# A change to a kernel

A Trainium2 kernel in raw Bass. Each change is traced through the code before it is run; then its result is given, and at the end why.

## The inputs

From the reference program:

~~~python
kernel_name = 'mk_conv_attn_hybrid_d2_conv_nchw384_r2_3d1904'
~~~

The reference program's inputs, by name, type and shape:

~~~text
x: float32 [16, 192, 32, 32]
L0_conv_ln_g: float32 [192, 32, 32]
L0_conv_ln_b: float32 [192, 32, 32]
L0_conv_wq_p: float32 [8, 24, 24]
L0_conv_bq_p: float32 [8, 24]
L0_conv_wq_d: float32 [192, 1, 3, 3]
L0_conv_bq_d: float32 [192]
L0_conv_wk_p: float32 [8, 24, 24]
L0_conv_bk_p: float32 [8, 24]
L0_conv_wk_d: float32 [192, 1, 3, 3]
L0_conv_bk_d: float32 [192]
L0_conv_wv_p: float32 [8, 24, 24]
L0_conv_bv_p: float32 [8, 24]
L0_conv_wv_d: float32 [192, 1, 3, 3]
L0_conv_bv_d: float32 [192]
L0_conv_alpha: float32 [8]
L0_conv_w_f: float32 [192, 192]
L0_conv_b_f: float32 [192]
L1_attn_W_qkv: float32 [576, 192]
L1_attn_W_proj: float32 [192, 192]
L1_attn_b_proj: float32 [192]
L1_ffn_gate_w: float32 [192, 4]
L1_ffn_gate_b: float32 [4]
L1_ffn_w1: float32 [4, 192, 768]
L1_ffn_b1: float32 [4, 768]
L1_ffn_w2: float32 [4, 768, 192]
L1_ffn_b2: float32 [4, 192]
~~~

## The kernel

This version passes the check below. Parts that the changes do not touch are left out, as marked.

~~~python
from contextlib import ExitStack
import concourse.bass as bass
from concourse import mybir
F32 = mybir.dt.float32
F32R = mybir.dt.float32r
BF16 = mybir.dt.bfloat16
ALU = mybir.AluOpType
ACT = mybir.ActivationFunctionType
AX = mybir.AxisListType.X
NEG = -3.0e38
P = 128
BANK = 512
def hybrid_block_kernel(nc, x, ln_g, ln_b, conv_w, conv_bias_row, conv_taps, conv_bias, alpha_rows, w_f_t, b_f,
                        w_qkv_a, w_qkv_b, w_proj, w_proj_t, b_proj, gate_w_a, gate_w_b, gate_b, w1_a, w1_b, b1_t,
                        w2, b2, out):
    B, C, SH, SW = x.shape
    N = SH * SW
    NC = N // P
    HALF = C // 2
    NH, HC = conv_w.shape[1], conv_w.shape[0]
    HPH = NH // 2
    CM = conv_w.shape[2]
    PW = SW + 2
    XP = 1160
    SL = SH * PW
    TAPS = [3 * dy + dx for dy in range(3) for dx in range(3)]
    SHIFT = [PW * dy + dx for dy in range(3) for dx in range(3)]
    STACKS = [TAPS[:5], TAPS[5:]]
    KROWS = [(HC + 1) * len(s) for s in STACKS]
    H, D = 6, C // 6
    GROUPS = [[0, 1], [2, 3], [4, 5]]
    SCALE = float(D) ** -0.5
    E = gate_w_a.shape[1]
    HID = w1_a.shape[1] // E
    J = HID // P
    CB = C - P
    QC = N // BANK
    TPC = BANK // P
    NT = QC * E * J
    assert (N, C, CB, QC, HC * NH) == (1024, 192, 64, 2, C) and KROWS[0] <= P
    scratch = nc.dram_tensor("padded_scratch", [C, XP], F32, kind="Internal").ap()
    inside_taps = nc.dram_tensor("inside_taps", [len(TAPS), SL], F32, kind="Internal").ap()
    mask_scratch = nc.dram_tensor("inside_scratch", [XP], F32, kind="Internal").ap()
    with ExitStack() as ctx:
        base = (nc.sbuf_base + 31) // 32 * 32
        place = [0]
        def at(name, shape, dt, offset):
            return nc.alloc_sbuf_tensor_at(name, shape, dt, offset=base + offset)
        def size(shape, dt):
            n = 1
            for s in shape[1:]:
                n *= s
            return (n * (2 if dt == BF16 else 4) + 31) // 32 * 32
        def sb(name, shape, dt=F32):
            t = at(name, shape, dt, place[0])
            place[0] += size(shape, dt)
            return t
        def sb_split(name, shape):
            hi = sb(name + "_hi", shape, F32R)
            src = at(name + "_src", shape, F32, place[0])
            lo = sb(name + "_lo", shape, F32R)
            return hi, lo, src
# ... lines 63 to 87 left out
        before = sb("before", [P, E, E])
# ... lines 89 to 98 left out
        rstd = sb("rstd", [P, 2, NC])
        mx = sb("mx", [P, NC, H])
        mx_far = sb("mx_far", [P, NC, H])
        mneg = [sb(f"mneg{g}", [P, NC, len(hs), 2], F32R) for g, hs in enumerate(GROUPS)]
        gs = sb("gs", [P, NC, E])
        gx = sb("gx", [P, NC, E])
        gcmp = sb("gcmp", [P, NC, E, E])
        geq = sb("geq", [P, NC, E, E])
        gsum = sb("gsum", [P, NC, 4])
        gate = sb("gate", [P, NC, E])
        t_sb = sb("t_sb", [P, NC, C])
        xn_at = place[0]
        xn = sb("xn", [HALF, 2, N])
        v_sb = at("v_sb", [P, NC, C], F32, xn_at)
        R_T = place[0]
        T0 = sb("T0_hi", [P, N], F32R)
        T1 = sb("T1", [P, N], F32R)
        T2 = sb("T2_lo", [P, N], F32R)
        sums1 = sb("sums1", [P, BANK])
        unscaled = [sb(f"unscaled{g}", [P, BANK]) for g in range(2)]
        mrow = [sb("mrow0", [2 * len(GROUPS[0]), N], F32R)]
        mrow += [at(f"mrow{g}", [2 * len(GROUPS[g]), N], F32R, R_T + 4096 * g) for g in (1, 2)]
        R = place[0]
        K = 1024
        ring = [[at(f"ring{s}_{k}", [P, 2, SL], F32, R + s * 17408 + k * 8704) for k in range(2)] for s in range(2)]
        xhat = at("xhat", [P, NC, 2 * P], F32, R)
        QS = at("QS", [P, H, N], F32R, R)
        KS = at("KS", [P, H, N], F32R, R + 24 * K)
        x_sb = at("x_sb", [HALF, 2, N], F32, R + 34 * K)
        qkve = [at(f"qkve{s}", [CM, N], F32, R + 34 * K + 4 * K * s) for s in range(2)]
        xpad = at("xpad", [HALF, 2, XP], F32, R + 34 * K)
        gb_sb = at("gb_sb", [HALF, 2, N], F32, R + 42 * K)
        qkt = at("qkt", [P, NC, 2, C], F32, R + 42 * K)
        QKh = at("QKh", [P, 3, N], F32R, R + 48 * K)
        QKl = at("QKl", [P, 3, N], F32R, R + 60 * K)
        aTa = at("aTa", [P, N], F32, R + 24 * K)
        aTb = at("aTb", [CB, N], F32, R + 28 * K)
        vp = at("vp", [HALF, 2, N], F32, R + 54 * K)
        PT = at("PT", [P, 8, BANK], F32, R + 56 * K)
        g32 = at("g32", [P, 2, BANK], F32, R + 50 * K)
        g_hi = at("g_hi", [P, 2, BANK], F32R, R + 54 * K)
        g_lo = at("g_lo", [P, 2, BANK], F32R, R + 58 * K)
        b2_bc = at("b2_bc", [P, E, C], F32, R + 62 * K)
        outs_a = at("outs_a", [P, QC, BANK], F32, R + 65 * K)
        outs_b = at("outs_b", [CB, QC, BANK], F32, R + 69 * K)
        sums = [at("sums0", [P, BANK], F32, R + 72 * K), sums1]
        w2_src = at("w2_src", [P, E * J, C], F32, R)
        grow = at("grow", [E, QC, BANK], F32, R + 65 * K)
        wp_src = [at(f"wp_src{i}", [P, C], F32, R + 65 * K + 768 * i) for i in range(4)]
        bp_src = at("bp_src", [P, 2], F32, R + 69 * K)
        bp_row = at("bp_row", [P, 2, P], F32, R + 70 * K)
        bpb = at("bpb", [P, C], F32, R + 72 * K)
        wtap = [at(f"wtap{s}", [P, NH, CM], F32, R + 54 * K + 3 * K * s) for s in range(2)]
        inside = at("inside", [1, XP], F32, R + 60 * K)
        ctx.enter_context(nc.sbuf_tensor("whole_map", [P, (R + 75 * K) // 4], F32))
        ps = ctx.enter_context(nc.psum_tensor("ps", [P, 8 * BANK], F32))
        def bank(b, n=1):
            return ps[:, b * BANK:(b + n) * BANK]
        names = []
        def sem(name):
            s = ctx.enter_context(nc.semaphore(name))
            names.append(s)
            return s
        conv_ps, qkT_ps, logit_ps, attnT_ps, mix_ps, y_ps = map(sem, "conv_ps qkT_ps logit_ps attnT_ps mix_ps y_ps".split())
        lnT_ps, qk_ps, v_ps, s_ps, mT_ps, st_ps, p_used, o_ps = map(
            sem, "lnT_ps qk_ps v_ps s_ps mT_ps st_ps p_used o_ps".split())
        gate_ps, gateT_ps, up_ps, down_ps, stat_ps, outT_ps = map(
            sem, "gate_ps gateT_ps up_ps down_ps stat_ps outT_ps".split())
        conv_sb, e_sb, mix_sb, T_hi, qk_hi, v_done, mrow_sb, p_sb, unscaled_sb, grow_sb, gexp_sb, gelu_sb, out_sb = map(
            sem, "conv_sb e_sb mix_sb T_hi qk_hi v_done mrow_sb p_sb unscaled_sb grow_sb gexp_sb gelu_sb out_sb".split())
        chain, qkT_sb, lm_sb, attn_sb, attnT_sb, y_sb, veps, xhat_sb, T_lo, qk_lo, mx_sb, mneg_sb, at_sb, o_sb = map(
            sem, "chain qkT_sb lm_sb attn_sb attnT_sb y_sb veps xhat_sb T_lo qk_lo mx_sb mneg_sb at_sb o_sb".split())
        gsub, lo_sb, t_acc, acc_sb, xstat, img_veps, xg_sb, xn_sb = map(
            sem, "gsub lo_sb t_acc acc_sb xstat img_veps xg_sb xn_sb".split())
        rstd_sb, tb_sb, ks_ones, img_rstd, pad_zero, padded = map(sem, "rstd_sb tb_sb ks_ones img_rstd pad_zero padded".split())
        ring_ld = [sem(f"ring_ld{p}") for p in range(4)]
        v_dma = [sem(f"v_dma{p}") for p in range(2)]
        stack_ld = [sem(f"stack_ld{n}") for n in range(3)]
        STACK_LOADS = [16 * 6, 16 * 6, 16 * 12]
        m_ld = [sem(f"m_ld{g}") for g in range(len(GROUPS))]
        b2_ld, x_ld, g_ld, b_ld, scr_w = map(sem, "b2_ld x_ld g_ld b_ld scr_w".split())
        started = sem("started")
        per_image = range(names[0].num, names[-1].num + 1)
        assert [s.num for s in names] == list(per_image)
        next_image, dram_written = map(sem, "next_image dram_written".split())
        w_ld = {k: sem("w_ld_" + k) for k in "conv small proj gate qkv w1a w1b w2 inside".split()}
        setup_pool, inside_zero, setup_dve, w2_split, setup_pe, setup_ready = map(
            sem, "setup_pool inside_zero setup_dve w2_split setup_pe setup_ready".split())
        RING = 16 * (len(TAPS) + len(STACKS))
        block = ctx.enter_context(nc.Block())
        def load_ring(sp, p):
            for s, taps in enumerate(STACKS):
                dst = ring[p % 2][s]
                for j, tap in enumerate(taps):
                    src = scratch[2 * p * HC:2 * (p + 1) * HC, SHIFT[tap]:SHIFT[tap] + SL]
                    sp.dma_start(dst[HC * j:HC * (j + 1), :, :],
                                 src.rearrange("(h c) l -> c h l", c=HC)).then_inc(ring_ld[p], 16)
                nt = len(taps)
                sp.dma_start(dst[HC * nt:HC * nt + nt, :, :],
                             inside_taps[taps[0]:taps[0] + nt, :].unsqueeze(1).to_broadcast([nt, 2, SL])
                             ).then_inc(ring_ld[p], 16)
        def load_image(sp, i):
            sp.dma_start(x_sb[:, :, :], x[i].rearrange("(h p) a b -> p h (a b)", h=2)).then_inc(x_ld, 16)
            sp.dma_start(gb_sb[:, :, :], ln_g.rearrange("(h p) a b -> p h (a b)", h=2)).then_inc(g_ld, 16)
        def load_shift(sp):
            sp.wait_ge(xg_sb, 2)
            sp.dma_start(gb_sb[:, :, :], ln_b.rearrange("(h p) a b -> p h (a b)", h=2)).then_inc(b_ld, 16)
        def store_padded(sp):
            sp.wait_ge(padded, 2)
            sp.dma_start(scratch.rearrange("(h p) l -> p h l", h=2), xpad[:, :, :]).then_inc(scr_w, 16)
            sp.wait_ge(scr_w, 16)
        def chained(dve):
            count = [0]
            def link(ins):
                count[0] += 1
                ins.then_inc(chain, 1)
                dve.wait_ge(chain, count[0])
            return link
        def image_norm_steps(dve, link):
            v = nc.vector
            def stats(q):
                if q == 0:
                    dve.wait_ge(x_ld, 16)
                ins = v.bn_stats(pstat[:, q, :], x_sb[:, q // 2, BANK * (q % 2):BANK * (q % 2 + 1)])
                if q == 3:
                    link(ins)
            def partition_mean():
                v.bn_aggr(pmv[:, :], pstat[:, :, :]).then_inc(xstat, 1)
            def deviation():
                dve.wait_ge(xstat, 1)
                dve.wait_ge(stat_ps, 1)
                link(v.tensor_copy(img[:, 0:1], bank(stat_bank)[0:HALF, 0:1]))
                link(v.tensor_tensor(img[:, 1:2], pmv[:, 0:1], img[:, 0:1], ALU.subtract))
                link(v.tensor_tensor(img[:, 2:3], img[:, 1:2], img[:, 1:2], ALU.mult))
                v.tensor_tensor(img[:, 3:4], img[:, 2:3], pmv[:, 1:2], ALU.add).then_inc(xstat, 1)
            def variance():
                dve.wait_ge(stat_ps, 2)
                v.tensor_scalar(img[:, 4:5], bank(stat_bank)[0:HALF, 1:2], 1e-5, None, ALU.add).then_inc(img_veps, 1)
            def gain(h):
                if h == 0:
                    dve.wait_ge(g_ld, 16)
                v.scalar_tensor_tensor(out=x_sb[:, h, :], in0=x_sb[:, h, :], scalar=img[:, 0:1],
                                       in1=gb_sb[:, h, :], op0=ALU.subtract, op1=ALU.mult).then_inc(xg_sb, 1)
            def shift(h):
                if h == 0:
                    dve.wait_ge(b_ld, 16)
                    dve.wait_ge(img_rstd, 1)
                    dve.wait_ge(xg_sb, 2)
                v.scalar_tensor_tensor(out=xn[:, h, :], in0=x_sb[:, h, :], scalar=img[:, 5:6], in1=gb_sb[:, h, :],
                                       op0=ALU.mult, op1=ALU.add).then_inc(xn_sb, 1)
            return stats, partition_mean, deviation, variance, gain, shift
        def start_image(eng, i):
            eng.wait_ge(next_image, i + 1)
            eng.sem_inc(started, 1)
        def average_mean(pe):
            pe.wait_ge(xstat, 1)
            nc.tensor.matmul(bank(stat_bank)[0:HALF, 0:1], ones_avg[:, :], pmv[:, 0:1], start=True, stop=True).then_inc(stat_ps, 1)
        def average_var(pe):
            pe.wait_ge(xstat, 2)
            nc.tensor.matmul(bank(stat_bank)[0:HALF, 1:2], ones_avg[:, :], img[:, 3:4], start=True, stop=True).then_inc(stat_ps, 1)
        def image_rstd(pool):
            pool.wait_ge(img_veps, 1)
            nc.gpsimd.tensor_tensor(img[:, 5:6], img[:, 4:5], minus_half[0:HALF, 0:1], ALU.pow).then_inc(img_rstd, 1)
        def pad_image(pool):
            pool.wait_ge(xn_sb, 2)
            nc.gpsimd.memset(xpad[:, :, :], 0.0).then_inc(pad_zero, 1)
            pool.wait_ge(pad_zero, 1)
            for h in range(2):
                inner = xpad[:, h, 0:PW * (SH + 2)].rearrange("p (a b) -> p a b", b=PW)[:, 1:SH + 1, 1:SW + 1]
                nc.gpsimd.tensor_copy(inner, xn[:, h, :].rearrange("p (a b) -> p a b", b=SW)).then_inc(padded, 1)
        STEPS = [(g, c, kb) for g in range(len(GROUPS)) for c in range(QC) for kb in range(TPC * (c + 1))]
        def half_done(g, c):
            return max(s for s, (gg, cc, _) in enumerate(STEPS) if (gg, cc) == (g, c)) + 1
        def query_range(c, kb):
            off = P * (kb - TPC * c) if kb >= TPC * c else 0
            return off, BANK - off
        PIECES = [(h, qc, k0, min(BANK, P * (qc + 1) - k0))
                  for h in range(H) for qc in range(NC) for k0 in range(0, P * (qc + 1), BANK)]
        PG = len(PIECES) // len(GROUPS)
        SG = len(STEPS) // len(GROUPS)
        LEAD = 6
        PIECES_PER_STEP = 2
        def pass1_schedule():
            before_steps = [("scores", n) for n in range(PG + LEAD)]
            before_steps[PG + 2:PG + 2] = [("maxima", 0, half) for half in range(QC)]
            n, g, at_step = PG + LEAD, 1, []
            for _ in STEPS:
                uses = []
                if g < len(GROUPS) and n >= PG * (g + 1):
                    uses += [("maxima", g, half) for half in range(QC)]
                    g += 1
                more = min(PIECES_PER_STEP, len(PIECES) - n)
                uses += [("scores", n + m) for m in range(more)]
                n += more
                at_step.append(uses)
            return before_steps, at_step
        PASS1_BEFORE, PASS1_AT = pass1_schedule()
        SLOTS = PASS1_BEFORE + [use for uses in PASS1_AT for use in uses]
        SLOT_BANK = {use: n % 4 if n < len(PASS1_BEFORE) else n % 2 for n, use in enumerate(SLOTS)}
        QK_ORDER = [(0, 0), (1, 0), (0, 1), (2, 0), (1, 1), (2, 1)]
        V_FIRST = 7
        QK_FIRST = 2
        LAST_GROUP = len(GROUPS) - 1
        AT_GROUP = QC * LAST_GROUP
        OUT_STEP = SG * LAST_GROUP + 9
        def out_bank(k):
            return k % 2 if k < TPC else 6 + k % 2
        OUT0 = 31
        STAT = 13
        BIAS0 = 8
        def acc_bank(idx, tt):
            return 2 + (TPC * idx + tt) % 6
        stat_use = (STAT // J + 1, 0)
        stat_bank = acc_bank(*stat_use)
        out_use = [(OUT0 // J + 1, 0), (OUT0 // J + 1, 1), (QC * E, 0), (QC * E, 1)]
        T_ORDER = []
        for n in range(NT + 2):
            if n >= J and n % J < 2:
                T_ORDER += [("sum", n // J - 1, 2 * (n % J) + tt, part) for part in (0, 1) for tt in (0, 1)]
            if BIAS0 <= n < BIAS0 + NC * E:
                T_ORDER.append(("bias", n - BIAS0))
        def t_count(*op):
            return T_ORDER.index(op) + 1
        @block.sync
        def _(sp):
            load_image(sp, 0)
            sp.dma_start(wp_src[0][0:P, :], w_proj[0:P, :]).then_inc(w_ld["proj"], 16)
            sp.dma_start(wp_src[1][0:CB, :], w_proj[P:C, :]).then_inc(w_ld["proj"], 16)
            sp.dma_start(wp_src[2][0:P, :], w_proj_t[0:P, :]).then_inc(w_ld["proj"], 16)
            sp.dma_start(wp_src[3][0:CB, :], w_proj_t[P:C, :]).then_inc(w_ld["proj"], 16)
            sp.dma_start(bp_src[:, 0:1], b_proj[0:P].rearrange("(p a) -> p a", a=1)).then_inc(w_ld["proj"], 16)
            sp.dma_start(bp_src[0:CB, 1:2], b_proj[P:C].rearrange("(p a) -> p a", a=1)).then_inc(w_ld["proj"], 16)
            sp.dma_start(bpb[:, :], b_proj.partition_broadcast(P)).then_inc(w_ld["proj"], 16)
            sp.dma_start(bf_bc[:, :], b_f.partition_broadcast(P)).then_inc(w_ld["small"], 16)
            sp.dma_start(gb_bc[:, :], gate_b.partition_broadcast(P)).then_inc(w_ld["small"], 16)
            sp.dma_start(b1_sb[:, :], b1_t).then_inc(w_ld["small"], 16)
            sp.dma_start(convb[:, :], conv_bias).then_inc(w_ld["small"], 16)
            sp.dma_start(wf_t[:, :, :], w_f_t.rearrange("(h p) o -> p h o", h=2)).then_inc(w_ld["small"], 16)
            sp.dma_start(ralpha[:, :], alpha_rows).then_inc(w_ld["small"], 16)
            sp.wait_ge(setup_pool, 2)
            sp.dma_start(mask_scratch.rearrange("(a l) -> a l", a=1), inside[:, :]).then_inc(w_ld["inside"], 16)
            sp.wait_ge(w_ld["inside"], 16)
            for tap in TAPS:
                sp.dma_start(inside_taps[tap:tap + 1, :],
                             mask_scratch[SHIFT[tap]:SHIFT[tap] + SL].rearrange("(a l) -> a l", a=1)
                             ).then_inc(dram_written, 16)
            sp.wait_ge(setup_pool, 1)
            for s, taps in enumerate(STACKS):
                nt = len(taps)
                for j, tap in enumerate(taps):
                    sp.dma_start(wconv[s][HC * j:HC * (j + 1), :, :], conv_w).then_inc(w_ld["conv"], 16)
                    sp.dma_start(wtap[s][HC * j:HC * (j + 1), :, :],
                                 conv_taps[tap].partition_broadcast(HC)).then_inc(w_ld["conv"], 16)
                sp.dma_start(wconv[s][HC * nt:HC * nt + nt, :, :],
                             conv_bias_row.partition_broadcast(nt)).then_inc(w_ld["conv"], 16)
                sp.dma_start(wtap[s][HC * nt:HC * nt + nt, :, :],
                             conv_taps[taps[0]:taps[0] + nt]).then_inc(w_ld["conv"], 16)
            sp.dma_start(wga_src[:, :], gate_w_a).then_inc(w_ld["gate"], 16)
            sp.dma_start(wgb_src[:, :], gate_w_b).then_inc(w_ld["gate"], 16)
            sp.dma_start(wqa_src[:, :], w_qkv_a).then_inc(w_ld["qkv"], 16)
            sp.dma_start(wqb_src[:, :], w_qkv_b).then_inc(w_ld["qkv"], 16)
            load_shift(sp)
            sp.dma_start(w1a_src[:, :], w1_a).then_inc(w_ld["w1a"], 16)
            sp.dma_start(w1b_src[:, :], w1_b).then_inc(w_ld["w1b"], 16)
            sp.dma_start(w2_src[:, :, :], w2).then_inc(w_ld["w2"], 16)
            store_padded(sp)
            sp.wait_ge(dram_written, 16 * len(TAPS))
            sp.wait_ge(w2_split, 1)
            for p in range(2):
                load_ring(sp, p)
            for p in range(2):
                sp.wait_ge(ring_ld[p], RING)
            for s in (x_ld, g_ld, b_ld):
                sp.wait_ge(s, 16)
            sp.wait_ge(setup_ready, 4)
            sp.sem_clear(per_image)
            sp.sem_inc(next_image, 1)
            with sp.Fori(0, B) as i:
                for h in range(NH):
                    if h in (2, 4):
                        p = 2 + (h - 2) // 2
                        sp.wait_ge(conv_ps, h)
                        load_ring(sp, p)
                    sp.wait_ge(conv_sb, h + 1)
                    if h == NH - 1:
                        sp.wait_ge(dram_written, i * (32 * QC) + 16 * len(TAPS))
                    sp.dma_start(vp[HC * (h % HPH):HC * (h % HPH + 1), h // HPH, :],
                                 qkve[h % 2][64:64 + HC, :]).then_inc(v_dma[h % 2], 16)
                def load_queries(j, first, end, signal):
                    for r, part in enumerate((QKh, QKl, QKh)):
                        sp.dma_start(QS[D * r:D * (r + 1), 2 * first + j:2 * end:2, :].bitcast(F32),
                                      part[D * j:D * (j + 1), first:end, :].bitcast(F32)).then_inc(signal, 16)
                def load_keys(j, first, end, signal):
                    for r, part in enumerate((QKh, QKh, QKl)):
                        sp.dma_start(KS[D * r:D * (r + 1), 2 * first + j:2 * end:2, :].bitcast(F32),
                                      part[64 + D * j:64 + D * (j + 1), first:end, :].bitcast(F32)).then_inc(signal, 16)
                def load_maxima(g):
                    sp.wait_ge(mrow_sb, QC * (g + 1))
                    for j, h in enumerate(GROUPS[g]):
                        sp.dma_start(QS[96:98, h, :].bitcast(F32), mrow[g][2 * j:2 * j + 2, :].bitcast(F32)
                                     ).then_inc(m_ld[g], 16)
                sp.wait_ge(qk_lo, QK_ORDER.index((0, 1)) + 1)
                for j in range(2):
                    load_queries(j, 0, 1, stack_ld[j])
                    load_keys(j, 0, 1, stack_ld[j])
                sp.wait_ge(qk_lo, 2 * len(GROUPS))
                for j in range(2):
                    load_queries(j, 1, len(GROUPS), stack_ld[2])
                    load_keys(j, 1, len(GROUPS), stack_ld[2])
                load_maxima(0)
                load_maxima(1)
                load_maxima(2)
                sp.wait_ge(o_ps, NC)
                load_image(sp, (i + 1) % B)
                sp.dma_start(b2_bc[:, :, :], b2.partition_broadcast(P)).then_inc(b2_ld, 16)
                load_shift(sp)
                store_padded(sp)
                sp.wait_ge(lnT_ps, 8)
                for p in range(2):
                    sp.wait_ge(ring_ld[p + 2], RING)
                    load_ring(sp, p)
                def store_output(c):
                    o_img = out[i].rearrange("c a b -> c (a b)")
                    sp.dma_start(o_img[0:P, BANK * c:BANK * (c + 1)], outs_a[:, c, :]).then_inc(dram_written, 16)
                    sp.dma_start(o_img[P:C, BANK * c:BANK * (c + 1)], outs_b[:, c, :]).then_inc(dram_written, 16)
                sp.wait_ge(out_sb, 2)
                store_output(0)
                for p in range(2):
                    sp.wait_ge(ring_ld[p], RING)
                for s in (x_ld, g_ld, b_ld, b2_ld):
                    sp.wait_ge(s, 16)
                sp.wait_ge(out_sb, 4)
                sp.sem_clear(per_image)
                sp.sem_inc(next_image, 1)
                store_output(1)
            sp.wait_ge(dram_written, B * 32 * QC + 16 * len(TAPS))
        @block.gpsimd
        def _(pool):
            g = nc.gpsimd
            g.memset(wconv[0][:, :, :], 0.0)
            g.memset(wconv[1][:, :, :], 0.0)
            g.memset(wtap[0][:, :, :], 0.0)
            g.memset(wtap[1][:, :, :], 0.0).then_inc(setup_pool, 1)
            g.memset(inside[:, :], 0.0).then_inc(inside_zero, 1)
            pool.wait_ge(inside_zero, 1)
            g.memset(inside[:, 0:PW * (SH + 2)].rearrange("p (a b) -> p a b", b=PW)[:, 1:SH + 1, 1:SW + 1], 1.0
                     ).then_inc(setup_pool, 1)
            g.memset(minus_half[:, :], -0.5)
            g.memset(ones_avg[:, :], 1.0 / HALF)
            g.memset(ones32[:, :], 1.0)
            g.memset(before[:, :, :], 0.0)
            g.memset(block_mask[:, :], 0.0)
            g.memset(ident[:, :], 0.0)
            g.memset(ident_bf[:, :], 0.0)
            g.memset(keep_q[:, :], 0.0)
            g.memset(keep_k[:, :], 0.0).then_inc(setup_pool, 1)
            pool.wait_ge(setup_pool, 3)
            for m in (ident, ident_bf):
                g.affine_select(out=m[:, :], in_=m[:, :], compare_op=ALU.not_equal, fill=1.0, base=0,
                                pattern=[[-1, P]], channel_multiplier=1)
            g.affine_select(out=keep_q[:, :], in_=keep_q[:, :], compare_op=ALU.is_ge, fill=NEG, base=0,
                            pattern=[[-1, P]], channel_multiplier=1)
            g.affine_select(out=keep_k[:, :], in_=keep_k[:, :], compare_op=ALU.is_ge, fill=NEG, base=0,
                            pattern=[[1, P]], channel_multiplier=-1)
            g.affine_select(out=before[:, :, :], in_=before[:, :, :], compare_op=ALU.is_ge, fill=1.0, base=0,
                            pattern=[[-1, E], [1, E]], channel_multiplier=0)
            bm = block_mask[:, :].rearrange("p (h c) -> p h c", c=HC)
            g.affine_select(out=bm, in_=bm, compare_op=ALU.is_ge, fill=NEG, base=0,
                            pattern=[[-HC, HPH], [0, HC]], channel_multiplier=1).then_inc(setup_pool, 1)
            pool.wait_ge(setup_pool, 4)
            g.affine_select(out=bm, in_=bm, compare_op=ALU.is_ge, fill=NEG, base=HC - 1,
                            pattern=[[HC, HPH], [0, HC]], channel_multiplier=-1).then_inc(setup_pool, 1)
            image_rstd(pool)
            pad_image(pool)
            pool.wait_ge(padded, 2)
            pool.sem_inc(setup_ready, 1)
            with pool.Fori(0, B) as i:
                start_image(pool, i)
                def token_rstd(count):
                    pool.wait_ge(veps, count)
                    ch = slice(TPC * ((count - 1) % 2), TPC * ((count - 1) % 2 + 1))
                    g.tensor_tensor(rstd[:, 1, ch], rstd[:, 0, ch], minus_half[:, 0:TPC], ALU.pow).then_inc(rstd_sb, 1)
                token_rstd(1)
                token_rstd(2)
                pool.wait_ge(xhat_sb, NC)
                g.tensor_tensor(t_sb[:, :, :], t_sb[:, :, :],
                                b2p_bc[:, :].unsqueeze(1).to_broadcast([P, NC, C]), ALU.add).then_inc(tb_sb, 1)
                pool.wait_ge(tb_sb, 1)
                g.memset(KS[96:98, :, :].bitcast(F32), 1.0).then_inc(ks_ones, 1)
                token_rstd(3)
                token_rstd(4)
                image_rstd(pool)
                pad_image(pool)
        @block.vector
        def _(dve):
            v = nc.vector
            link = chained(dve)
            stats, partition_mean, deviation, variance, gain, shift = image_norm_steps(dve, link)
            for q in range(4):
                stats(q)
            partition_mean()
            dve.wait_ge(setup_pool, 5)
# ... lines 501 to 535 left out
            with dve.Fori(0, B) as i:
# ... lines 537 to 539 left out
                def conv_qk(h):
                    dve.wait_ge(qkT_ps, h + 1)
                    src = bank(4 + h % 2).rearrange("p (k j c) -> p k j c", j=2, c=32)[:, :, :, 0:HC]
                    v.tensor_copy(qkt[:, :, :, HC * h:HC * (h + 1)], src).then_inc(qkT_sb, 1)
                def channel_logits(f):
                    dve.wait_ge(logit_ps, f + 1)
                    link(v.scalar_tensor_tensor(out=lm[:, f, :], in0=bank(6 + f)[0:HALF, 0:HALF],
                                                scalar=ralpha[:, f:f + 1], in1=block_mask[:, :],
                                                op0=ALU.mult, op1=ALU.add))
                    v.tensor_reduce(sm[:, f:f + 1], lm[:, f, :], AX, ALU.max, negate=True).then_inc(lm_sb, 1)
                def channel_attention(f):
                    dve.wait_ge(e_sb, f + 1)
                    link(v.reciprocal(sm[:, 4 + f:5 + f], sm[:, 2 + f:3 + f]))
                    v.tensor_scalar(lm[:, f, :], lm[:, f, :], sm[:, 4 + f:5 + f], None, ALU.mult).then_inc(attn_sb, 1)
                    dve.wait_ge(attnT_ps, f + 1)
                    v.tensor_copy(attn_t[:, f, :], bank(6 + f)[0:HALF, P:P + HALF]).then_inc(attnT_sb, 1)
# ... lines 556 to 563 left out
                def token_stats(k, done, count):
                    dve.wait_ge(done, count)
                    ins = v.bn_stats(tstat[:, k, :], t_sb[:, k, :])
                    if k % TPC:
                        v.bn_aggr(tmv[:, k - 1, :], tstat[:, k - 1, :])
                    link(ins)
                    if k % TPC == TPC - 1:
                        link(v.bn_aggr(tmv[:, k, :], tstat[:, k, :]))
                        ch = slice(k - TPC + 1, k + 1)
                        v.tensor_scalar(rstd[:, 0, ch], tmv[:, ch, 1], 1e-5, None, ALU.add).then_inc(veps, 1)
                def normed(a, j):
                    dve.wait_ge(rstd_sb, 2 * a + j + 1)
                    for k in range(TPC * j, TPC * (j + 1)):
                        v.tensor_scalar(xhat[:, k, 0:C], t_sb[:, k, :], tmv[:, k, 0:1], rstd[:, 1, k:k + 1],
                                        ALU.subtract, ALU.mult)
                        v.tensor_scalar(xhat[:, k, C:2 * P], t_sb[:, k, P:C], tmv[:, k, 0:1], rstd[:, 1, k:k + 1],
                                        ALU.subtract, ALU.mult).then_inc(xhat_sb, 1)
                def low_channels(a, j):
                    cols = slice(BANK * j, BANK * (j + 1))
                    dve.wait_ge(T_hi, 4 * a + 2 * j + 1)
                    v.tensor_tensor(T2[:, cols], bank(4 + 2 * j), T0[:, cols].bitcast(F32), ALU.subtract
                                    ).then_inc(T_lo, 1)
                    dve.wait_ge(T_hi, 4 * a + 2 * j + 2)
                    v.tensor_tensor(T1[64:P, cols], bank(5 + 2 * j)[64:P, :], T1[64:P, cols].bitcast(F32),
                                    ALU.subtract).then_inc(T_lo, 1)
                def low_qk(n):
                    f, nh = QK_ORDER[n]
                    dve.wait_ge(qk_hi, n + 1)
                    v.tensor_tensor(QKl[:, f, BANK * nh:BANK * (nh + 1)], bank(n % 4),
                                    QKh[:, f, BANK * nh:BANK * (nh + 1)].bitcast(F32), ALU.subtract).then_inc(qk_lo, 1)
                def channel_mixed(k):
                    dve.wait_ge(y_ps, k + 1)
                    v.tensor_tensor(t_sb[:, k, :], bank(k % 4)[:, 0:C], bf_bc[:, :], ALU.add).then_inc(y_sb, 1)
# ... lines 597 to 604 left out
                normed(0, 1)
                for n in range(QK_FIRST):
                    low_qk(n)
                low_channels(0, 1)
                for n in range(QK_FIRST, 6):
                    low_qk(n)
                def score_max(n):
                    h, qc, k0, keys = PIECES[n]
                    dve.wait_ge(s_ps, n + 1)
                    dst = mx if k0 == 0 else mx_far
                    v.tensor_reduce(dst[:, qc, h:h + 1], bank(SLOT_BANK["scores", n])[:, 0:keys], AX, ALU.max
                                    ).then_inc(mx_sb, 1)
                def minus_max(g):
                    dve.wait_ge(mx_sb, PG * (g + 1))
                    hs = slice(2 * g, 2 * g + 2)
                    link(v.tensor_tensor(mx[:, TPC:NC, hs], mx[:, TPC:NC, hs], mx_far[:, TPC:NC, hs], ALU.max))
                    src = mx[:, :, hs]
                    link(v.tensor_scalar(mneg[g][:, :, :, 0], src, -1.0, None, ALU.mult))
                    v.scalar_tensor_tensor(out=mneg[g][:, :, :, 1], in0=src, scalar=-1.0,
                                           in1=mneg[g][:, :, :, 0].bitcast(F32),
                                           op0=ALU.mult, op1=ALU.subtract).then_inc(mneg_sb, 1)
                def maxima_of(uses):
                    for use in uses:
                        if use[0] == "scores":
                            score_max(use[1])
                            if (use[1] + 1) % PG == 0:
                                minus_max(use[1] // PG)
                def quarter(n):
                    return slice(BANK // 4 * n, BANK // 4 * (n + 1))
                def reciprocals(g, n):
                    dve.wait_ge(unscaled_sb, QC * (g + 1))
                    link(v.reciprocal(sums[g][:, quarter(n)], sums[g][:, quarter(n)]))
                def scaled(g, c):
                    half = slice(64 * c, 64 * (c + 1))
                    v.tensor_tensor(aTa[64 * g:64 * (g + 1), BANK * c:BANK * (c + 1)], unscaled[g][half, :],
                                    sums[g][half, :], ALU.mult).then_inc(at_sb, 1)
                def last_scaled(c, n):
                    g = LAST_GROUP
                    dve.wait_ge(p_used, half_done(g, c))
                    dve.wait_ge(at_sb, AT_GROUP + TPC * c)
                    link(v.reciprocal(sums[0][0:64, quarter(n)], bank(6 + c)[64:P, quarter(n)]))
                    v.tensor_tensor(aTb[:, BANK * c + P * n:BANK * c + P * (n + 1)], bank(6 + c)[0:64, quarter(n)],
                                    sums[0][0:64, quarter(n)], ALU.mult).then_inc(at_sb, 1)
# ... lines 648 to 657 left out
                def attended(k):
                    dve.wait_ge(o_ps, k + 1)
                    v.tensor_tensor(t_sb[:, k, :], bank(out_bank(k))[:, 0:C], t_sb[:, k, :], ALU.add).then_inc(o_sb, 1)
# ... lines 661 to 672 left out
                def attended_pair(k):
                    for kk in (k, k + 1):
                        attended(kk)
                    for kk in (k, k + 1):
                        token_stats(kk, o_sb, kk + 1)
                def onto_tokens(op, k, ins):
                    at = T_ORDER.index(op)
                    before_it = [n for n in range(at) if chunk_of(T_ORDER[n]) == k]
                    if before_it:
                        dve.wait_ge(t_acc, before_it[-1] + 1)
                    ins().then_inc(t_acc, 1)
                def chunk_of(op):
                    return op[1] // E if op[0] == "bias" else TPC * (op[1] // E) + op[2]
                def gating():
                    bc = lambda a: a.unsqueeze(2).to_broadcast([P, NC, E])
                    dve.wait_ge(gateT_ps, 1)
                    src = bank(6)[:, 0:NC * E].rearrange("p (k e) -> p k e", e=E)
                    link(v.tensor_tensor(gs[:, :, :], src, gb_bc[:, :].unsqueeze(1).to_broadcast([P, NC, E]), ALU.add))
                    link(v.tensor_reduce(gsum[:, :, 0], gs[:, :, :], AX, ALU.max))
                    v.tensor_tensor(gs[:, :, :], gs[:, :, :], bc(gsum[:, :, 0]), ALU.subtract).then_inc(gsub, 1)
# ... lines 693 to 706 left out
                def gate_weights():
                    bc = lambda a: a.unsqueeze(2).to_broadcast([P, NC, E])
                    link(v.tensor_reduce(gs[:, :, :], gcmp[:, :, :, :], AX, ALU.add))
                    link(v.scalar_tensor_tensor(out=gate[:, :, :], in0=gs[:, :, :], scalar=1.5, in1=gx[:, :, :],
                                                op0=ALU.is_lt, op1=ALU.mult))
                    v.tensor_reduce(gsum[:, :, 1], gate[:, :, :], AX, ALU.add)
                    link(v.tensor_reduce(gsum[:, :, 2], gx[:, :, :], AX, ALU.add))
                    link(v.scalar_tensor_tensor(out=gsum[:, :, 3], in0=gsum[:, :, 2], scalar=1e-9, in1=gsum[:, :, 1],
                                                op0=ALU.mult, op1=ALU.add))
                    link(v.reciprocal(gsum[:, :, 1], gsum[:, :, 3]))
                    link(v.tensor_tensor(gate[:, :, :], gate[:, :, :], bc(gsum[:, :, 1]), ALU.mult))
                def low_part(n):
                    dve.wait_ge(gelu_sb, n + 1)
                    v.tensor_tensor(g_lo[:, n % 2, :], g32[:, n % 2, :], g_hi[:, n % 2, :].bitcast(F32),
                                    ALU.subtract).then_inc(lo_sb, 1)
                def bias_term(m):
                    k, e = m // E, m % E
                    if m == 0:
                        dve.wait_ge(b2_ld, 16)
                    onto_tokens(("bias", m), k, lambda: v.scalar_tensor_tensor(
                        out=t_sb[:, k, :], in0=b2_bc[:, e, :], scalar=gate[:, k, e:e + 1], in1=t_sb[:, k, :],
                        op0=ALU.mult, op1=ALU.add))
                def expert_sum(idx, pair):
                    c, e = idx // E, idx % E
                    dve.wait_ge(down_ps, J * (idx + 1))
                    for op in [op for op in T_ORDER if op[:2] == ("sum", idx) and op[2] // 2 == pair]:
                        tt, part = op[2:]
                        k = TPC * c + tt
                        src = bank(acc_bank(idx, tt))[:, C * part:C * (part + 1)]
                        onto_tokens(op, k, lambda: v.scalar_tensor_tensor(
                            out=t_sb[:, k, :], in0=src, scalar=gate[:, k, e:e + 1], in1=t_sb[:, k, :],
                            op0=ALU.mult, op1=ALU.add))
# ... lines 739 to 764 left out
        def _(act):
            a = nc.scalar
            act.sem_inc(setup_ready, 1)
            with act.Fori(0, B) as i:
                start_image(act, i)
                def conv_out(h):
                    act.wait_ge(conv_ps, h + 1)
                    if h >= 2:
                        act.wait_ge(qkT_ps, h - 1)
                        act.wait_ge(v_dma[h % 2], 16 * (h // 2))
                    a.activation(qkve[h % 2][:, :], bank(2 * (h % 2), 2)[0:CM, :], ACT.Identity,
                                 bias=convb[:, h:h + 1]).then_inc(conv_sb, 1)
                def channel_exp(f):
                    act.wait_ge(lm_sb, f + 1)
                    a.activation(lm[:, f, :], lm[:, f, :], ACT.Exp, bias=sm[:, f:f + 1],
                                 accum_out=sm[:, 2 + f:3 + f]).then_inc(e_sb, 1)
                def mixing(f):
                    act.wait_ge(mix_ps, f + 1)
                    a.activation(mix[:, f, :], bank(6 + f)[0:HALF, 2 * P:2 * P + C], ACT.Copy).then_inc(mix_sb, 1)
# ... lines 784 to 790 left out
                def high_channels(norm, j):
                    for b, dst in ((4 + 2 * j, T0), (5 + 2 * j, T1)):
                        act.wait_ge(lnT_ps, 4 * norm + b - 3)
                        a.activation(dst[:, BANK * j:BANK * (j + 1)], bank(b), ACT.Copy).then_inc(T_hi, 1)
                def values_out(k):
                    act.wait_ge(v_ps, k + 1)
                    a.activation(v_sb[:, k, :], bank(4 + k % 4)[:, 0:C], ACT.Copy).then_inc(v_done, 1)
                def maxima_row(g, half):
                    act.wait_ge(mT_ps, QC * g + half + 1)
                    a.activation(mrow[g][:, BANK * half:BANK * (half + 1)],
                                 bank(SLOT_BANK["maxima", g, half])[0:2 * len(GROUPS[g]), :], ACT.Copy
                                 ).then_inc(mrow_sb, 1)
                def half_out(g, c):
                    act.wait_ge(p_used, half_done(g, c))
                    half = slice(64 * c, 64 * (c + 1))
                    a.activation(unscaled[g][half, :], bank(6 + c)[0:64, :], ACT.Copy)
                    a.activation(sums[g][half, :], bank(6 + c)[64:P, :], ACT.Copy).then_inc(unscaled_sb, 1)
                high_channels(0, 0)
                for n in range(6):
                    if n == QK_FIRST:
                        high_channels(0, 1)
                    f, nh = QK_ORDER[n]
                    act.wait_ge(qk_ps, n + 1)
                    a.activation(QKh[:, f, BANK * nh:BANK * (nh + 1)], bank(n % 4), ACT.Copy).then_inc(qk_hi, 1)
                for k in range(V_FIRST):
                    values_out(k)
                for half in range(QC):
                    maxima_row(0, half)
                for k in range(V_FIRST, NC):
                    values_out(k)
                for signal, loads in zip(stack_ld, STACK_LOADS):
# ... lines 822 to 838 left out
                def outputs(c):
                    for part, rows, dst in ((0, P, outs_a[:, c, :]), (1, CB, outs_b[:, c, :])):
                        act.wait_ge(outT_ps, 2 * c + part + 1)
                        a.activation(dst, bank(acc_bank(*out_use[2 * c + part]))[0:rows, :], ACT.Copy
                                     ).then_inc(out_sb, 1)
                def gate_rows():
                    for c in range(QC):
                        act.wait_ge(gate_ps, c + 1)
                        a.activation(grow[:, c, :], bank(6 + c)[0:E, :], ACT.Copy).then_inc(grow_sb, 1)
                def gate_exp():
                    act.wait_ge(gsub, 1)
                    a.activation(gx[:, :, :], gs[:, :, :], ACT.Exp).then_inc(gexp_sb, 1)
# ... lines 851 to 869 left out
        def _(pe):
# ... lines 871 to 883 left out
            with pe.Fori(0, B) as i:
# ... lines 885 to 898 left out
                def conv_transposes(h):
                    pe.wait_ge(conv_sb, h + 1)
                    if h >= 2:
                        pe.wait_ge(qkT_sb, h - 1)
                    for k in range(NC):
                        last = t.transpose(bank(4 + h % 2)[:, 64 * k:64 * k + 56],
                                           qkve[h % 2][0:56, P * k:P * (k + 1)], ident[0:56, 0:56])
                    last.then_inc(qkT_ps, 1)
                def channel_products(f):
                    ch = slice(HALF * f, HALF * (f + 1))
                    pe.wait_ge(qkT_sb, HPH * (f + 1))
                    for k in range(NC):
                        last = t.matmul(bank(6 + f)[0:HALF, 0:HALF], qkt[:, k, 1, ch], qkt[:, k, 0, ch],
                                        start=k == 0, stop=k == NC - 1)
                    last.then_inc(logit_ps, 1)
                def attention_transpose(f):
                    pe.wait_ge(attn_sb, f + 1)
                    t.transpose(bank(6 + f)[0:HALF, P:P + HALF], lm[:, f, :], ident[0:HALF, 0:HALF]).then_inc(attnT_ps, 1)
                def mixing(f):
                    pe.wait_ge(attnT_sb, f + 1)
                    t.matmul(bank(6 + f)[0:HALF, 2 * P:2 * P + C], attn_t[:, f, :], wf_t[:, f, :],
                             start=True, stop=True).then_inc(mix_ps, 1)
                def input_and_first_heads(k):
                    o = bank(k % 4)
                    for f in range(2):
                        t.matmul(o[:, HALF * f:HALF * (f + 1)], xn[:, f, P * k:P * (k + 1)], ident[0:HALF, 0:HALF],
                                 start=f == 0, stop=False, skip_group_check=True)
                    t.matmul(o[:, 0:C], vp[:, 0, P * k:P * (k + 1)], mix[:, 0, :], start=False, stop=False,
                             skip_group_check=True)
                def last_heads(k):
                    t.matmul(bank(k % 4)[:, 0:C], vp[:, 1, P * k:P * (k + 1)], mix[:, 1, :], start=False, stop=True,
                             skip_group_check=True).then_inc(y_ps, 1)
# ... lines 931 to 955 left out
                def norm_transposes(norm, j):
                    pe.wait_ge(xhat_sb, NC * norm + TPC * (j + 1))
                    for b, c0 in ((4 + 2 * j, 0), (5 + 2 * j, P)):
                        for kk in range(TPC):
                            last = t.transpose(bank(b)[:, P * kk:P * (kk + 1)],
                                               xhat[:, TPC * j + kk, c0:c0 + P], ident[:, :])
                        last.then_inc(lnT_ps, 1)
                norm_transposes(0, 0)
                def parts(wa_hi, wa_lo, wb_hi, wb_lo):
                    return ((T0, wa_hi), (T0, wa_lo), (T2, wa_hi), (T1, wb_hi), (T1, wb_lo))
# ... lines 966 to 979 left out
                def values_of_tokens(k):
                    if k >= 4:
                        pe.wait_ge(v_done, k - 3)
                    for m, (act_part, w_part) in enumerate(qkv):
                        last = t.matmul(bank(4 + k % 4)[:, 0:C], act_part[:, P * k:P * (k + 1)],
                                        w_part[:, 2 * C:3 * C], start=m == 0, stop=m == 4)
                    last.then_inc(v_ps, 1)
                for n in range(QK_FIRST):
                    queries_keys(n)
                norm_transposes(0, 1)
                for n in range(QK_FIRST, 6):
                    queries_keys(n)
                for k in range(V_FIRST):
                    values_of_tokens(k)
                def bank_read(b, end):
                    uses = [use for use in SLOTS[:end] if SLOT_BANK[use] == b]
                    if uses:
                        kind, *n = uses[-1]
                        if kind == "scores":
                            pe.wait_ge(mx_sb, n[0] + 1)
                        else:
                            pe.wait_ge(mrow_sb, QC * n[0] + n[1] + 1)
# ... lines 1002 to 1017 left out
                def transposed_maxima(g, half):
                    b = SLOT_BANK["maxima", g, half]
                    bank_read(b, SLOTS.index(("maxima", g, half)))
                    pe.wait_ge(mneg_sb, g + 1)
                    for kk in range(TPC):
                        last = t.matmul(bank(b)[0:2 * len(GROUPS[g]), P * kk:P * (kk + 1)],
                                        mneg[g][:, TPC * half + kk, :, :].rearrange("p h r -> p (h r)"), ident_r[:, :],
                                        start=True, stop=True)
                    last.then_inc(mT_ps, 1)
                def pass1(uses):
                    for use in uses:
                        if use[0] == "scores":
                            query_scores(use[1])
                        else:
                            transposed_maxima(*use[1:])
                pass1(PASS1_BEFORE[:PG])
                pass1(PASS1_BEFORE[PG:])
                for k in range(V_FIRST, NC):
                    values_of_tokens(k)
                pe.wait_ge(v_done, NC)
# ... lines 1038 to 1071 left out
                def output_projection(k):
                    pe.wait_ge(at_sb, AT_GROUP + (TPC if k < TPC else TPC + 1 if k == TPC else NC))
                    if k == 0:
                        pe.wait_ge(mrow_sb, QC * len(GROUPS))
                    if k % TPC >= 2:
                        pe.wait_ge(o_sb, k - 1)
                    o = bank(out_bank(k))[:, 0:C]
                    t.matmul(o, aTa[:, P * k:P * (k + 1)], w2pa[:, :], start=True, stop=False)
                    t.matmul(o, aTb[:, P * k:P * (k + 1)], w2pb[:, :], start=False, stop=True).then_inc(o_ps, 1)
# ... lines 1081 to 1090 left out
                def gate_scores():
                    for c in range(QC):
                        for m, (act_part, w_part) in enumerate(parts(wga_hi, wga_lo, wgb_hi, wgb_lo)):
                            last = t.matmul(bank(6 + c)[0:E, :], w_part[:, :], act_part[:, BANK * c:BANK * (c + 1)],
                                            start=m == 0, stop=m == 4)
                        last.then_inc(gate_ps, 1)
                def gate_transposes():
                    pe.wait_ge(grow_sb, QC)
                    for k in range(NC):
                        last = t.transpose(bank(6)[:, E * k:E * (k + 1)],
                                           grow[:, k // TPC, P * (k % TPC):P * (k % TPC + 1)], ident[0:E, 0:E])
                    last.then_inc(gateT_ps, 1)
                def up(n):
                    c, e, j = n // (E * J), n // J % E, n % J
                    if n >= 2:
                        pe.wait_ge(gelu_sb, n - 1)
                    for m, (act_part, w_part) in enumerate(parts(w1a_hi, w1a_lo, w1b_hi, w1b_lo)):
                        last = t.matmul(bank(n % 2), w_part[:, HID * e + P * j:HID * e + P * (j + 1)],
                                        act_part[:, BANK * c:BANK * (c + 1)], start=m == 0, stop=m == 4)
                    last.then_inc(up_ps, 1)
                def bank_free(idx, tt, sums=True):
                    pos = TPC * idx + tt - 6
                    if pos >= 0:
                        pe.wait_ge(t_acc, t_count("sum", pos // TPC, pos % TPC, 1))
                    if sums and (idx, tt) == stat_use:
                        pe.wait_ge(img_veps, 1)
                    if sums and (idx, tt) in out_use:
                        pe.wait_ge(out_sb, out_use.index((idx, tt)) + 1)
# ... lines 1119 to 1139 left out
                def out_transposes(c):
                    pe.wait_ge(t_acc, t_count("sum", E * (c + 1) - 1, TPC - 1, 1))
                    for part, c0, rows in ((0, 0, P), (1, P, CB)):
                        use = out_use[2 * c + part]
                        bank_free(*use, sums=False)
                        for kk in range(TPC):
                            last = t.transpose(bank(acc_bank(*use))[0:rows, P * kk:P * (kk + 1)],
                                               t_sb[:, TPC * c + kk, c0:c0 + rows], ident[:, :])
                        last.then_inc(outT_ps, 1)
# ... lines 1149 to 1180 left out
def kernel(**inputs):
# ... lines 1182 to 1188 left out
    def per_kind(parts):
        pad = np.zeros(parts[0].shape[:-1] + (32 - hc,), f)
        return np.ascontiguousarray(np.concatenate([parts[0], pad, parts[1], pad, parts[2]], axis=-1))
# ... lines 1192 to 1200 left out
    def ab(m):
        return np.ascontiguousarray(m[:128]), np.ascontiguousarray(np.concatenate([m[128:], m[128:]]))
# ... lines 1203 to 1218 left out
    aps = [nc.dram_tensor(k, v.shape, mybir.dt.from_np(v.dtype), kind="ExternalInput").ap() for k, v in arrays.items()]
    out = nc.dram_tensor("out", a["x"].shape, F32, kind="ExternalOutput").ap()
# ... lines 1221 to 1224 left out
~~~

## The check

Each version is built for the chip and then run in the instruction-level simulator with its race detector on. The run must end, and the outputs must be finite and agree with the reference within bounds. A version can fail by a data race, a semaphore race, a deadlock, NaN or inf, wrong values, a read of memory that it has not written, or a refusal by the build. The simulator fills memory that was never written with NaN and refuses most reads of bytes that still belong to an earlier tile. The race detector takes semaphore waits and drains, with what follows from them, as order. Queue order serves between TensorE's matmuls and transposes, except in the row-tile case below; on another engine it does not order a compute instruction's write after an earlier compute instruction's read, whatever the distance. It also counts as data races, when nothing orders them, two engines on one PSUM bank and 32-partition quadrant, reads included; two matmuls from different row tiles of one tiling mode into one bank and quadrant; and two Pool instructions in which different Q7 cores both read or both write the same 16 partitions, the cores being counted from each operand's start partition. A wait on an engine's compute instruction covers its earlier compute instructions. Most reads of SBUF or PSUM bytes last written under another tensor's name are refused, padding included.

## Change 1, to the kernel above

~~~diff
--- before.py
+++ after.py
@@ -297,7 +297,7 @@
         SLOT_BANK = {use: n % 4 if n < len(PASS1_BEFORE) else n % 2 for n, use in enumerate(SLOTS)}
         QK_ORDER = [(0, 0), (1, 0), (0, 1), (2, 0), (1, 1), (2, 1)]
         V_FIRST = 7
-        QK_FIRST = 2
+        QK_FIRST = 3
         LAST_GROUP = len(GROUPS) - 1
         AT_GROUP = QC * LAST_GROUP
         OUT_STEP = SG * LAST_GROUP + 9
~~~

### Trace

1. The diff has one hunk: `QK_FIRST` goes from 2 to 3. The name is used in three printed places.
   - TensorE: `for n in range(QK_FIRST): queries_keys(n)` stands before `norm_transposes(0, 1)`.
   - ScalarE: `if n == QK_FIRST: high_channels(0, 1)`.
   - VectorE: `for n in range(QK_FIRST): low_qk(n)` stands before `low_channels(0, 1)`.
   - Touched: T0, T1, T2, QKh, QKl, PSUM banks 0 to 7, and semaphores `lnT_ps`, `T_hi`, `T_lo`, `qk_ps`, `qk_hi`, `qk_lo`.

2. Which pieces move? `QK_ORDER = [(0, 0), (1, 0), (0, 1), (2, 0), (1, 1), (2, 1)]`, unpacked as `f, nh = QK_ORDER[n]`. n=0 and n=1 have nh=0, token columns 0..511. n=2 is (0, 1), token columns 512..1023. With the value 2, only nh=0 pieces preceded the second half of the transposes. With 3, the piece (0, 1) precedes it on all three engines.

3. Who writes T columns 512..1023? `high_channels(0, 1)` writes T0 and T1 from banks 6 and 7, after `act.wait_ge(lnT_ps, 4 * norm + b - 3)`, so `lnT_ps` 3 and 4. `low_channels(0, 1)` writes T2 and T1[64:P] after `T_hi` 3 and 4 and raises `T_lo` to 3 and 4. `lnT_ps` reaches 1 and 2 in `norm_transposes(0, 0)`, and 3 and 4 only in `norm_transposes(0, 1)`. The other calls that raise it belong to the later norm, as its thresholds show.

4. New TensorE order in the first image: `norm_transposes(0, 0)`, queries_keys 0, 1, 2, then `norm_transposes(0, 1)`. The body of `queries_keys` is left out. Its product for (0, 1) needs the second half of T as moving data: `low_qk(2)` subtracts `QKh[:, 0, 512:1024]` from bank 2, and QKh is indexed by token. The input comes from `parts`, that is T0, T2 and T1.

5. Can any version of the second half exist when piece 2 runs? It requires `lnT_ps` 3, which TensorE issues only after piece 2 in its own stream. A semaphore wait for the half (`T_lo` at 4, or `T_hi` beyond 2) can therefore never pass. The cycle would be: TensorE at queries_keys(2) waits on `T_lo`; VectorE has not reached `low_channels(0, 1)`; ScalarE has not reached `high_channels(0, 1)`; `norm_transposes(0, 1)` is behind the stuck TensorE wait.

6. Do the other two engines offer a way out? ScalarE trips: n=0 waits `qk_ps` 1, n=1 waits 2, n=2 waits 3, and only at n=3 does it call `high_channels(0, 1)`. So ScalarE also stands on `act.wait_ge(qk_ps, n + 1)` with 3. VectorE: `low_qk(2)` does `dve.wait_ge(qk_hi, n + 1)` with 3, ahead of `low_channels(0, 1)`. Neither can produce the half before piece 2 is complete. The second half of T is thus strictly after piece 2 on every engine.

7. Could piece 2 run without a wait? The wait line is unseen. Were it tied to n == `QK_FIRST`, or absent for n=2, TensorE would read T0, T1 and T2 columns 512..1023 before this image's write. In the first image those T tiles have no printed earlier write under their names, and ScalarE's later write would be unordered against the read only if `qk_ps` did not cover it. It does cover it, so that case would be a read of unwritten bytes rather than a race. The original order needed a wait of TensorE on `T_lo` 4 before piece 2, because the subtraction into T2 is on another engine; a wait keyed by nh is the natural way to state it.

8. Remaining places, briefly. Bank use is n % 4, so piece 2 uses bank 2 and piece 3 uses bank 3; banks 4 to 7 belong to the transposes and values. The sync wait `qk_lo` at `QK_ORDER.index((0, 1)) + 1` is 3 and does not depend on `QK_FIRST`. `xhat` lies at R, 8 KiB long, while QS also starts at R. The query DMAs wait for `qk_lo` 3, which now comes before `norm_transposes(0, 1)` reads xhat token chunks 4..7. That overwrite hazard would matter only if piece 2 could complete.

9. Weighing: piece (0, 1) is asked for before its input can be produced, on all three engines. With a data wait on T in `queries_keys`, TensorE, ScalarE and VectorE stop in the first image, certain on every schedule. The alternative, a wait that does not guard piece 2, ends in a read of unwritten T or in a race on xhat. A pass is not reachable either way; the deadlock is the more likely first failure.

Verdict before the run: it deadlocks (chance of passing: 2 in 100).

### Result

The version deadlocked.

~~~text
DeadlockException: Deadlock detected!
simulate(): machine quiescent with 35 timeline(s) still parked — deadlock:
  core 0 I-1440: parked on SemWait { wait: SyncWait { sync_type: semaphore, id: 107, ant_name: Some("qk_ps"), wait_mode: sem_ge_imm, wait_value: Some(3), wait_reg: None }, receive_overhead_ns: 8 }
  core 0 I-2090: parked on SemWait { wait: SyncWait { sync_type: semaphore, id: 141, ant_name: Some("T_lo"), wait_mode: sem_ge_imm, wait_value: Some(4), wait_reg: None }, receive_overhead_ns: 12 }
  core 0 I-308: parked on SemWait { wait: SyncWait { sync_type: semaphore, id: 142, ant_name: Some("qk_lo"), wait_mode: sem_ge_imm, wait_value: Some(3), wait_reg: None }, receive_overhead_ns: 0 }
[cut]
~~~

## Trying a fix

Steps 5 and 6 found it: piece 2, `(0, 1)`, holds TensorE on `T_lo` 4, ScalarE on `qk_ps` 3; sync follows on `qk_lo` 3. With `QK_FIRST` kept at 3, `QK_ORDER` must supply three nh=0 pieces first; every engine unpacks that list.

~~~diff
--- before.py
+++ after.py
@@ -296,5 +296,5 @@
         SLOTS = PASS1_BEFORE + [use for uses in PASS1_AT for use in uses]
         SLOT_BANK = {use: n % 4 if n < len(PASS1_BEFORE) else n % 2 for n, use in enumerate(SLOTS)}
-        QK_ORDER = [(0, 0), (1, 0), (0, 1), (2, 0), (1, 1), (2, 1)]
+        QK_ORDER = [(0, 0), (1, 0), (2, 0), (0, 1), (1, 1), (2, 1)]
         V_FIRST = 7
         QK_FIRST = 3
~~~

Pieces 0 to 2 then need only `T_lo` 2, and the second half is produced before piece 3. The sync threshold computed from `QK_ORDER` becomes 4, behind `norm_transposes(0, 1)`, so the query loads no longer threaten `xhat`. Banks still rotate by `n % 4`, and six pieces remain. The risk is the left-out `queries_keys`: its wait is likely keyed by nh, but one tied to n equal to 2 would deadlock again. Chance of passing: 88 in 100.

The patched version passed the check.

The pass confirms that piece 2 no longer needs the second half, though not on a chip. The left-out wait was guessed as "likely keyed by nh"; the run rules out the feared deadlock. "every engine unpacks that list" is too wide: `f, nh = QK_ORDER[n]` is printed for VectorE and ScalarE, and sync uses only an index. The patch cures the fault with `QK_FIRST` at 3; it gives up the first stack loads' start after three pieces, now four.

## Why change 1 failed

The rule comes from the code: `QK_FIRST` may not exceed the position in `QK_ORDER` of the first piece with nh=1, since that constant sets how many pieces precede the second half of the transposes. Before the change both were 2, which is the largest value that the rule allows with that order.

A chip would hang too: the Trainium skill, Debugging Trainium Hangs, names an unsatisfiable set of semaphore waits as a cause. Not run on a chip.

The trace in hindsight. Step 5 decided it, with step 6 closing off the other engines. The message settles the doubt left in steps 5 and 7: TensorE stands at a wait before piece 2, so the unguarded read of step 7 does not arise, and the xhat overwrite in step 8 is never reached. The patched version has neither: its piece 2 is `(2, 0)`, and `(0, 1)` again follows `norm_transposes(0, 1)`.

Step 1 is false in "The name is used in three printed places": the printed uses are five, two loops on TensorE, one test on ScalarE and two loops on VectorE. Nothing rests on that count. Steps 4, 5, 7 and 9 leaned on the left-out body of `queries_keys`; its wait was inferred from the dataflow.

To carry over. When a constant moves work ahead of a producer stage on several in-order engine streams, look up which data half the moved index reads, and check that the semaphore value it needs can be reached by instructions placed before it on every engine involved.
